# A change to a kernel

A Trainium2 kernel in raw Bass. Each change is traced through the code before it is run; then its result is given, and at the end why.

## The inputs

From the reference program:

~~~python
kernel_name = 'mk_seq_preln_d2_jaxref_r8_3d6d4e'
~~~

The reference program's inputs, by name, type and shape:

~~~text
L0_attn_x: float32 [1, 2048, 128]
L0_attn_w_qkv: float32 [384, 128]
L0_attn_w_proj: float32 [128, 128]
L0_attn_q_norm_w: float32 [8]
L0_attn_k_norm_w: float32 [8]
L0_ffn_w_freq_real: float32 [128, 128]
L0_ffn_w_freq_imag: float32 [128, 128]
L0_ffn_bias: float32 [128]
L1_attn_Wq: float32 [128, 128]
L1_attn_bq: float32 [128]
L1_attn_Wk: float32 [128, 128]
L1_attn_bk: float32 [128]
L1_attn_Wv: float32 [128, 128]
L1_attn_bv: float32 [128]
L1_attn_Wo: float32 [128, 128]
L1_attn_bo: float32 [128]
L1_attn_stdp: float32 [16]
L1_ffn_Wq: float32 [128, 2560]
L1_ffn_Wkv: float32 [128, 5120]
L1_ffn_Ws: float32 [128, 40]
L1_ffn_Wd: float32 [128, 40]
L1_ffn_Wo: float32 [64, 640]
~~~

## The kernel

This version passes the check below. Parts that the changes do not touch are left out, as marked.

~~~python
from contextlib import ExitStack
import numpy as np
import concourse.bass as bass
from concourse import mybir
F32 = mybir.dt.float32
F32R = mybir.dt.float32r
BF16 = mybir.dt.bfloat16
ALU = mybir.AluOpType
ACT = mybir.ActivationFunctionType
AX = mybir.AxisListType
P = 128
T = 2048
NT = T // P
D = 128
CH = 512
NC = T // CH
TPC = CH // P
H0, D0 = 16, 8
GH = 4
NG = H0 // GH
H1, E1, D1 = 8, 5, 64
TOP = 3
LN_EPS = 1e-5
RMS_EPS = 1e-6
NEG = -1e30
NP0, NP1 = 6, 5
NS = 2
NR = 2
LOW = -3e38
M1 = NT // 2
U1 = NC * M1
ACC = 6
RING0, RING1 = (4, 5, 7), (2, 3, 4, 5, 7)
# ... lines 34 to 36 left out
REST1 = (0.4, 0.55)
STAGE1 = (2.2, 3.0, 3.7)
MAX1 = 2.0
KEEP = {"pj": 28, "mix": 20, "lin": 14, "gates": 16, "end": 26}
def preparation0():
    out, late = [], None
    for g in range(NG):
        out += [(("stagek", g), 3), (("k", g, 0), 1), (("k", g, 1), 1)]
        if late:
            out.append((late, 1))
        out += [(("stageq", g), 3), (("q", g, 0), 1)]
        if g == 0:
            out += [(("rest", 0), 1), (("rest", 1), 1)]
        late = None
        for c in range(NC):
            if c + 1 < NC:
                out.append((("q", g, c + 1), 1))
            if c + 2 < NC:
                out.append((("k", g, c + 2), 1))
            items = []
            for i in range(TPC):
                for b in range(c + 1):
                    n = min(GH, TPC // (i + 1)) if b == c else 1
                    items += [(("max", g, c, i, b, h, n), 1) for h in range(0, GH, n)]
            if late:
                items.insert(5, (late, 1))
            out += items + [(("m", g, c), 0.5)]
            late = ("q2", g, c)
    return out + [(late, 1)]
# ... lines 66 to 80 left out
    at = lambda n: REST1[0] + REST1[1] * (n - TPC)
# ... lines 82 to 84 left out
        end = at(TPC * c + TPC - 1) + 0.2
        out += [(end + 1.2, hiq[c]), (end + 1.8, loq[c]), (end + 2.6, t[c][2])]
    return out
def preparation1():
    out = first_head()
    for h in range(H1):
        u = U1 * h
        first, last = PROJ1_SECOND if h == 1 else PROJ1
        start, step = u - U1 + first, (last - first) / NT
        if h:
            out += [(start - 1.6, ("w", h)), (start - 0.9, ("gate", h))]
            for n in range(NT):
                out += [(start + step * (n + j / 3), ("proj", h, n, j)) for j in range(3)]
            for c in range(NC):
                end = start + step * TPC * (c + 1)
                out += [(end + STAGE1[0], ("hik", h, c)), (end + STAGE1[0] + 0.01, ("hiq", h, c))]
                out += [(end + STAGE1[1], ("lok", h, c)), (end + STAGE1[1] + 0.01, ("loq", h, c))]
                out += [(end + STAGE1[2] + 0.3 * w, ("t", h, c, w)) for w in range(3)]
                if c % 2:
                    out.append((end + STAGE1[2] + 0.65, ("kd", h, c // 2)))
        for c in range(NC):
            if h == 0 and c == 0:
                continue
            end = u + M1 * c - MAX1
            start = end - M1 if c > 1 else u - MAX1 + 0.4 if c else u - U1 + last + STAGE1[2] + 0.9
            if h == 0 and c == 1:
                start, end = 5.0, end + 0.4
            if h == 0 and c == 2:
                start += 1.1
            pairs = [(h, TPC * c + i, p) for p in range(NC // 2) for i in range(TPC)]
            items = [("dif", *pairs[0])]
            for a, b in zip(pairs, pairs[1:] + [None]):
                items += [("dif", *b)] if b else []
                items.append(("max", *a))
            out += [(start + (end - start) * k / len(items), item) for k, item in enumerate(items)]
            out += [(end, ("m", h, c)), (end + 1.35, ("q2", h, c))]
    return sorted(out, key=lambda p: p[0])
def paced(preparation, units):
    places = {("q2", 0, c): MAX0[c] for c in range(NC)}
    places |= {("q2", g, NC - 1): units * g + MAX0[-1] for g in range(1, NG)}
    at, knots, costs = 0.0, [(0.0, -30.0)], []
    for step, cost in preparation:
        if step in places:
            knots.append((at, places[step]))
        costs.append(at)
        at += cost
    return [(float(np.interp(a, *zip(*knots))), step) for a, (step, _) in zip(costs, preparation)]
def merge(preparation, units, foreground):
    seq, i = [], 0
    for u in range(2 * units):
        while i < len(preparation) and preparation[i][0] < u / 2:
            seq.append(preparation[i][1])
            i += 1
        seq += foreground(u // 2, u % 2)
    assert i == len(preparation)
    return seq
class Ring:
    def __init__(self, banks, seq, by_dve, by_act):
        self.banks = banks
        self.turn, self.read, self.by_act, self.order = {}, {}, by_act, []
        counts = {True: 0, False: 0}
        for step in seq:
            if step[0] in by_dve + by_act:
                a = step[0] in by_act
                counts[a] += 1
                self.turn[step], self.read[step] = len(self.order), counts[a]
                self.order.append(step)
    def bank(self, step):
        return self.banks[self.turn[step] % len(self.banks)]
def build(nc, A):
    ctx = ExitStack()
    with ctx:
        def sem(name):
            return ctx.enter_context(nc.semaphore(name))
        def sbuf(stack, name, shape, dt=F32):
            return stack.enter_context(nc.sbuf_tensor(name, shape, dt))
        ps = ctx.enter_context(nc.psum_tensor("ps", [P, 8, CH], F32))
        x = sbuf(ctx, "x", [P, NT, D])
        ident = sbuf(ctx, "ident", [P, P])
# ... lines 164 to 174 left out
        sm = lambda name, shape, dt=F32: sbuf(small, name, shape, dt)
        wgate = sm("wgate", [P, 2, H1 * E1])
        wlin = sm("wlin", [P, 4, D])
        blin = sm("blin", [P, 3, D])
        bqcol = sm("bqcol", [P, 1])
        stdp = sm("stdp", [P, 3, H0])
        blockm = sm("blockm", [P, D])
        bd = sm("bd", [P, 2, D])
        bsum = sm("bsum", [P, H0])
        lden = sm("lden", [P, 2, TPC, H0])
        identr = sm("identr", [P, P], F32R)
        maskr = sm("maskr", [P, 2, P], F32R)
# ... lines 187 to 197 left out
        mix = s0("mix", [P, P])
# ... lines 199 to 217 left out
        xnT = s0("xnT", [P, T])
        linear = ExitStack()
        lt = sbuf(linear, "lt", [P, 2, 2, CH])
        aT = sbuf(linear, "aT", [P, T])
        a_n = sbuf(linear, "a_n", [P, NT, D])
# ... lines 223 to 225 left out
        qfT = sbuf(linear, "qfT", [P, T])
        kf = sbuf(linear, "kf", [P, NT, D])
        vf = sbuf(linear, "vf", [P, NT, D + 2])
# ... lines 229 to 275 left out
        s_load1 = sem("s_load1")
# ... lines 277 to 296 left out
        s_stagev = sem("s_stagev")
        s_turn0 = sem("s_turn0")
        s_read0d = sem("s_read0d")
        s_read0a = sem("s_read0a")
# ... lines 301 to 318 left out
        s_lin = sem("s_lin")
        s_lind = sem("s_lind")
        s_lina = sem("s_lina")
        s_lden = sem("s_lden")
        s_at = sem("s_at")
        s_aT = sem("s_aT")
        s_lq = sem("s_lq")
# ... lines 326 to 374 left out
        for c in range(NC):
# ... lines 376 to 380 left out
                if c == NC - 1 and kind in ("sd", "sd2"):
                    after0 += [(u + 2.0 + 1.6 * i, ("kv", b)) for b in ((0,) if kind == "sd" else (1, 2))]
            u += 1.8 + 1.6 * 9
            i = 3 * c
            for a, step in enumerate((("lin", i), ("lin", i + 1), ("ex", i), ("el", i), ("lin", i + 2), ("ex", i + 1),
                                      ("el", i + 1), ("ex", i + 2), ("el", i + 2))):
                after0.append((u + 0.8 * a, step))
            if c == NC - 1:
                after0.append((u + 3.3, ("keep", "lin")))
# ... lines 390 to 397 left out
        SEQ0 = merge(by_place(paced(preparation0(), 2 * N0) + after0), 2 * N0 * NG + 36, foreground0)
        NORM = {step: i for i, step in enumerate(
            [s for s in SEQ0 if s[0] in ("sd", "sd2")] + [("sd3", c) for c in range(NC)])}
        assert [s for s in SEQ0 if s[0] in ("pj", "mix")] == [
            ({"sd": "pj", "sd2": "mix"}[s[0]], s[1]) for s in NORM if s[0] != "sd3"]
        SEQ1 = merge(by_place(preparation1() + after1), U1 * H1 + 16, foreground1)
        ring0 = Ring(RING0, SEQ0, ("max", "F", "pj", "mix", "lin"), ("k", "q", "q2", "at", "lt", "lt2"))
        ring1 = Ring(RING1, SEQ1, ("proj", "max", "F", "y"), ("t", "dif", "q2", "zt"))
        PAIR1 = [step[1:] for step in SEQ1 if step[0] == "dif"]
        assert PAIR1 == [step[1:] for step in SEQ1 if step[0] == "max"]
        SLOT1 = {pair: i for i, pair in enumerate(PAIR1)}
        def wait_read(eng, ring, step):
            a, d = (s_read0a, s_read0d) if ring is ring0 else (s_read1a, s_read1d)
            eng.wait_ge(a if step[0] in ring.by_act else d, ring.read[step])
        def wait_turn(eng, ring, step):
            eng.wait_ge(s_turn0 if ring is ring0 else s_turn1, ring.turn[step] + 1)
        def diag(c, jt):
            return max(0, P * (jt - TPC * c))
        SUMS_DVE, SUMS_POOL = [], {}
        for step in SEQ1:
# ... lines 418 to 424 left out
        def wait_experts(eng, step):
            _, h, n, j = step
            if step in SUMS_DVE:
                eng.wait_ge(s_gaddv, SUMS_DVE.index(step) + 1)
            else:
                eng.wait_ge(s_gadd, SUMS_POOL[step if step in SUMS_POOL else ("proj", h, n, 2)])
        def wait_chunk_experts(eng, h, c, j):
            for n in (TPC * c + 2, TPC * c + 3):
                if n % 2 or ("proj", h, n, j) in SUMS_DVE:
                    wait_experts(eng, ("proj", h, n, j))
        def ranks(eng, order_after, hs, tiles):
            pairs = slice(2 * tiles.start, 2 * tiles.stop)
            rk = rank[:, pairs, hs, :]
            for r in range(1, E1):
                lo, hi = slice(0, E1 - r), slice(r, E1)
                b = beats[r][:, pairs, hs, :]
                order_after(eng.tensor_tensor(rk[:, :, :, lo], rk[:, :, :, lo], b, ALU.add))
                order_after(eng.tensor_tensor(rk[:, :, :, hi], rk[:, :, :, hi], b, ALU.subtract))
            return eng.tensor_scalar(topk[:].rearrange("p n a h e -> p (n a) h e")[:, pairs, hs, :], rk, TOP - 0.5, None,
                                     ALU.is_lt)
        first, rest = slice(0, GH), slice(GH, H0)
        def heads(i, hs):
            n = hs.stop - hs.start
            hh = slice(H0 * i + hs.start, H0 * i + hs.stop)
            a = qkv[:, :, 0:2 * D].rearrange("p n (h d) -> p n h d", d=D0)[:, :, hh, :]
            w = normw[:, i, :].unsqueeze(1).unsqueeze(1).to_broadcast([P, NT, n, D0])
            cos, sin = (rope[:, :, r, :].unsqueeze(2).to_broadcast([P, NT, n, D0 // 2]) for r in range(2))
            return a, ms[:, :, hh], tmp[:, :, hh, :], w, cos, sin
# ... lines 453 to 473 left out
        def by_expert(queue, eng, mc, i):
            h, c = mc // NC, mc % NC
            if i < TPC:
                n = TPC * c + i
                eng.tensor_tensor(onm[:, i] if h else z[:, n], on[:, i, :].unsqueeze(1).to_broadcast([P, E1, D1]),
                                  topk[:, n, 0, h, :].unsqueeze(2).to_broadcast([P, E1, D1]),
                                  ALU.mult).then_inc(s_onm, 1)
            if i and h:
                n = TPC * c + i - 1
                queue.wait_ge(s_onm, TPC * mc + i)
                eng.tensor_tensor(z[:, n], z[:, n], onm[:, i - 1], ALU.add).then_inc(s_z, 1)
# ... lines 485 to 527 left out
        def _(pe):
            def transpose_tiles(src, ready, count):
                for c in range(NC):
                    pe.wait_ge(ready, count(c))
                    for i in range(TPC):
                        n = TPC * c + i
                        mm = pe.transpose(ps[:, c, P * i:P * (i + 1)], src[:, n, :], ident[:])
                    mm.then_inc(s_tp, 1)
            pe.wait_ge(s_load, 16 * 12)
            transpose_tiles(xn, s_xn, lambda c: c + 1)
            for n in range(NT):
# ... lines 539 to 541 left out
                pe.matmul(ps[:, 4 + n % 4, 0:3 * D], xnT[:, P * n:P * (n + 1)], wqkv[:],
                          start=True, stop=True).then_inc(s_qkv, 1)
            pe.wait_ge(s_qkvev, NT)
            pe.wait_ge(s_const, 1)
            pe.matmul(ps[:, 0, 0:P], wfreq[:, 0, :], dft[:, 0, :], start=True, stop=False)
            pe.matmul(ps[:, 0, 0:P], wfreq[:, 1, :], dft[:, 1, :], start=False, stop=True)
            pe.matmul(ps[:, 1, 0:P], wfreq[:, 1, :], dft[:, 0, :], start=True, stop=False)
            pe.matmul(ps[:, 1, 0:P], wfreq[:, 0, :], ndft[:], start=False, stop=True).then_inc(s_mixw, 1)
            pe.wait_ge(s_mixc, 1)
            pe.matmul(ps[:, 2, 0:P], ab[:, 0, :], dft[:, 0, :], start=True, stop=False)
            pe.matmul(ps[:, 2, 0:P], ab[:, 1, :], ndft[:], start=False, stop=True).then_inc(s_mixw, 1)
            pe.wait_ge(s_mixc, 2)
            def take(ring, step):
                turn = ring.turn[step]
                if turn >= len(ring.banks):
                    wait_read(pe, ring, ring.order[turn - len(ring.banks)])
                return ring.bank(step)
            def chunk_transposes(ring, step, src, rows=P):
                b = take(ring, step)
                for i in range(TPC):
                    mm = pe.transpose(ps[0:rows, b, P * i:P * (i + 1)], src(i), ident[:])
                return mm
            def keep_clock(bank, kind):
                for _ in range(KEEP[kind]):
                    pe.transpose(ps[:, bank, 0:P], ident[:], ident[:])
            def key_values(c):
                pe.wait_ge(s_exp, 2 * N0 * NG)
                pe.wait_ge(s_lind, 3 * (c + 1))
                for n in range(TPC * c, TPC * (c + 1)):
                    mm = pe.matmul(ps[:, 0, 0:D + 2], kf[:, n, :], vf[:, n, :], start=n == 0, stop=n == NT - 1)
                return mm
            for step in SEQ0:
                kind = step[0]
                if kind == "k":
                    _, g, c = step
                    pe.wait_ge(s_stagek, g + 1)
                    chunk_transposes(ring0, step, lambda i: stagek[:, TPC * c + i, :, :].rearrange(
                        "p h r -> p (h r)")).then_inc(s_turn0, 1)
                elif kind in ("q", "q2"):
                    _, g, c = step
# ... lines 582 to 584 left out
                    chunk_transposes(ring0, step, lambda i: stageq[:, TPC * c + i, :, :].rearrange(
                        "p h r -> p (h r)")).then_inc(s_turn0, 1)
                elif kind == "max":
                    _, g, c, i, b, h, n = step
# ... lines 589 to 597 left out
                    if n > 1:
                        mm = pe.matmul(ps[:, bank, 0:w * n].rearrange("p (a k) -> p a k", a=n)[:, :, w - P:w], identr[:],
                                       maskr[:, 0, :].unsqueeze(1).to_broadcast([P, n, P]),
                                       start=False, stop=True, skip_group_check=True)
                    mm.then_inc(s_turn0, 1)
                elif kind == "S":
                    u = step[1]
# ... lines 605 to 618 left out
                elif kind == "V":
                    k = step[1]
                    g, (c, jt) = k // N0, STEPS0[k % N0]
                    off = diag(c, jt)
                    pe.wait_ge(s_stagev, g + 1)
                    pe.wait_ge(s_exp, 2 * k + 2)
                    if jt == 0 and g * NC + c:
# ... lines 626 to 632 left out
                elif kind == "F":
# ... lines 634 to 636 left out
                    chunk_transposes(ring0, step,
                                     lambda i: oT[:, m % 2, P * i:P * (i + 1)]).then_inc(s_turn0, 1)
                elif kind in ("at", "lt", "lt2"):
                    c = step[1]
                    if kind == "at":
                        wait_read(pe, ring0, ("F", NG - 1, c))
                    else:
                        pe.wait_ge(s_xn, NC + NORM["sd" if kind == "lt" else "sd2", c] + 1)
                    chunk_transposes(ring0, step, lambda i: xn[:, TPC * c + i, :]).then_inc(s_turn0, 1)
                elif kind == "lin":
                    i = step[1]
                    b = take(ring0, step)
                    wait_read(pe, ring0, ("lt2", i // 3))
                    pe.wait_ge(s_load1, 16 * 16)
                    if i % 3 == 0:
                        mm = pe.matmul(ps[:, b, :], wlin[:, 0, :], xnT[:, CH * (i // 3):CH * (i // 3 + 1)],
                                       start=True, stop=True)
                    else:
                        for a in range(2):
                            n = TPC * (i // 3) + 2 * (i % 3 - 1) + a
                            mm = pe.matmul(ps[:, b, 2 * D * a:2 * D * (a + 1)], xnT[:, P * n:P * (n + 1)],
                                           wlin[:, 1:3, :].rearrange("p a d -> p (a d)"), start=True, stop=True)
                    mm.then_inc(s_turn0, 1)
                elif kind == "kv":
                    key_values(step[1])
                elif kind == "keep":
                    keep_clock(1, step[1])
                elif kind in ("pj", "mix"):
                    c = step[1]
                    b = take(ring0, step)
                    wait_read(pe, ring0, ("at" if kind == "pj" else "lt", c))
                    for i in range(TPC):
                        n = TPC * c + i
                        mm = pe.matmul(ps[:, b, P * i:P * (i + 1)], xnT[:, P * n:P * (n + 1)],
                                       (wproj if kind == "pj" else mix)[:], start=True, stop=True)
                    mm.then_inc(s_turn0, 1)
            items = 3 * NC
            key_values(NC - 1).then_inc(s_lin, 1)
            pe.wait_ge(s_lind, items + 1)
            def numerators(c):
                if c >= 1:
                    pe.wait_ge(s_lden, c)
                for i in range(TPC):
                    n = TPC * c + i
                    pe.matmul(ps[:, c, P * i:P * (i + 1)], qfT[:, P * n:P * (n + 1)], bd[:, 0, :],
                              start=True, stop=True)
                    mm = pe.matmul(ps[:, 5, H0 * i:H0 * (i + 1)], qfT[:, P * n:P * (n + 1)], bsum[:],
                                   start=True, stop=True)
                mm.then_inc(s_lin, 1)
            def output(c):
                pe.wait_ge(s_lind, items + 2 + c)
                for i in range(TPC):
                    mm = pe.transpose(ps[:, c, P * i:P * (i + 1)], a_n[:, TPC * c + i, :], ident[:])
                mm.then_inc(s_at, 1)
                pe.wait_ge(s_aT, c + 1)
                if c >= 2:
                    pe.wait_ge(s_res, c - 1)
                for i in range(TPC):
                    n = TPC * c + i
                    mm = pe.matmul(ps[:, 6 + c % 2, P * i:P * (i + 1)], aT[:, P * n:P * (n + 1)], wlin[:, 3, :],
                                   start=True, stop=True)
                mm.then_inc(s_pj, 1)
            def transposes3(c):
                pe.wait_ge(s_xn, NC + NORM["sd3", c] + 1)
                for i in range(TPC):
                    mm = pe.transpose(ps[:, c, P * i:P * (i + 1)], xn[:, TPC * c + i, :], ident[:])
                mm.then_inc(s_tp, 1)
            def logits(c):
                pe.wait_ge(s_xnT, NC + c + 1)
                for i in range(TPC):
                    n = TPC * c + i
                    mm = pe.matmul(ps[:, 4 + c, 80 * i:80 * (i + 1)], xnT[:, P * n:P * (n + 1)],
                                   wgate[:, :, :].rearrange("p a f -> p (a f)"), start=True, stop=True)
                mm.then_inc(s_g1, 1)
# ... lines 711 to 715 left out
                if c >= 3:
                    transposes3(c - 3)
            logits(0)
            transposes3(2)
            logits(1)
            logits(2)
            transposes3(3)
            logits(3)
            pe.wait_ge(s_g2, NC)
            for step in SEQ1:
                kind = step[0]
                if kind == "proj":
# ... lines 728 to 733 left out
                    pe.matmul(o, xh[:, t], wl[:, j, :], start=False, stop=False)
                    pe.matmul(o, xl[:, t], wh[:, j, :], start=False, stop=True).then_inc(s_turn1, 1)
                elif kind == "t":
                    _, h, c, w = step
# ... lines 738 to 740 left out
                elif kind in ("dif", "max"):
# ... lines 742 to 750 left out
                    pe.matmul(ps[:, bank, :], q1T[h % 2][:, P * it:P * (it + 1)], keys,
                              start=True, stop=True).then_inc(s_turn1, 1)
                elif kind == "q2":
                    _, h, c = step
# ... lines 755 to 820 left out
        def _(act):
# ... lines 822 to 840 left out
            for step in SEQ0:
                kind = step[0]
                if kind in ("k", "q", "q2"):
# ... lines 844 to 848 left out
                    if kind == "k":
                        if g == 1:
                            act.wait_ge(s_pconst, 2)
                        for h in range(GH):
                            rows = slice(32 * h, 32 * h + 32)
                            ins = nc.scalar.activation(kM[g % 2][rows, h, CH * c:CH * (c + 1)], ps[rows, b, :],
                                                       ACT.Copy)
                        ins.then_inc(s_read0a, 1)
                    else:
                        nc.scalar.activation(qT[:, g % 2, CH * c:CH * (c + 1)], ps[:, b, :],
                                             ACT.Copy).then_inc(s_read0a, 1)
                elif kind == "S":
                    u = step[1]
# ... lines 862 to 868 left out
                elif kind == "O":
# ... lines 870 to 872 left out
                    if m >= 2:
                        wait_turn(act, ring0, ("F", (m - 2) // NC, (m - 2) % NC))
                    nc.scalar.activation(oT[:, m % 2, :], ps[:, ACC, :], ACT.Copy).then_inc(s_oT, 1)
                elif step == ("rest", 0):
                    act.wait_ge(s_ms, 2)
                    nc.scalar.activation(msg[:, :, :, GH:], msg[:, :, :, GH:], ACT.Sqrt, bias=eps[:, 1:2],
                                         scale=1.0 / D0).then_inc(s_rms, 1)
                elif kind in ("at", "lt", "lt2"):
                    c = step[1]
                    wait_turn(act, ring0, step)
                    nc.scalar.activation(xnT[:, CH * c:CH * (c + 1)], ps[:, ring0.bank(step), :],
                                         ACT.Copy).then_inc(s_read0a, 1)
                elif step == ("pj", NC - 1):
                    for i in range(2):
                        ins = nc.scalar.activation(k2T[i][D1:D1 + 1, :], ones[D1:D1 + 1, :].to_broadcast([1, T]), ACT.Copy)
                    ins.then_inc(s_row1, 1)
                elif kind == "ex":
                    i = step[1]
                    if i % 3 == 0:
                        wait_read(act, ring0, ("lin", i))
                    else:
                        act.wait_ge(s_lq, i - i // 3)
                    w = 2 * D if i % 3 else CH
                    nc.scalar.activation(lt[:, i % 2, 0, 0:w], lt[:, i % 2, 0, 0:w], ACT.Exp).then_inc(s_lina, 1)
            def cast_weights(h):
                act.wait_ge(s_w, 48 * (h + 1))
                for j in range(3):
                    if h:
                        wait_turn(act, ring1, ("proj", h - 1, NT - 1, j))
                    nc.scalar.activation(wh[:, j, :], wraw[:, j, :], ACT.Copy).then_inc(s_whi, 1)
            cast_weights(0)
            def tokens(c):
                act.wait_ge(s_tp, NC + c + 1)
                q = slice(CH * c, CH * (c + 1))
                nc.scalar.activation(xh[:, q], ps[:, c, :], ACT.Copy)
                nc.scalar.activation(xnT[:, q], ps[:, c, :], ACT.Copy).then_inc(s_xnT, 1)
            for c in range(NC + 1):
                if c < NC:
                    act.wait_ge(s_at, c + 1)
                    nc.scalar.activation(aT[:, CH * c:CH * (c + 1)], ps[:, c, :], ACT.Copy).then_inc(s_aT, 1)
                if c >= 3:
                    tokens(c - 3)
            def gate_exponents(c):
                act.wait_ge(s_g1, c + 1)
                nc.scalar.activation(gate[:, TPC * c:TPC * (c + 1)].rearrange("p n a h e -> p (n a h e)"),
                                     ps[:, 4 + c, 0:80 * TPC], ACT.Exp, scale=-1.0).then_inc(s_g2, 1)
            gate_exponents(0)
            tokens(2)
# ... lines 921 to 924 left out
            for step in SEQ1:
# ... lines 926 to 928 left out
                elif kind == "hik":
# ... lines 930 to 933 left out
                    nc.scalar.activation(sk1[:].rearrange("p n (a d) -> p n a d", a=2).bitcast(F32R),
                                         h_qk[:, 1, TPC * c:TPC * (c + 1), :].unsqueeze(2).to_broadcast([P, TPC, 2, D1]),
                                         ACT.Copy).then_inc(s_hik, 1)
                elif kind == "hiq":
                    _, h, c = step
# ... lines 939 to 941 left out
                    nc.scalar.activation(sq1[:, :, 0:D1].bitcast(F32R), h_qk[:, 0, TPC * c:TPC * (c + 1), :],
                                         ACT.Copy).then_inc(s_hiq, 1)
                elif kind == "t":
                    _, h, c, w = step
# ... lines 946 to 990 left out
        def _(dve):
            v = nc.vector
            order = [0]
            def link(ins):
                order[0] += 1
                ins.then_inc(s_dve, 1)
                dve.wait_ge(s_dve, order[0])
            def statistics(first, count):
                for n in range(first, first + count):
                    ins = v.bn_stats(stats[:, n, :], x[:, n, :])
                link(ins)
                for n in range(first, first + count):
                    ins = v.bn_aggr(meanvar[:, n, :], stats[:, n, :])
                ins.then_inc(s_mv, 1)
            def norm(first, count):
                for n in range(first, first + count):
                    ins = v.tensor_scalar(xn[:, n, :], x[:, n, :], meanvar[:, n, 0:1], rstd[:, n:n + 1],
                                          ALU.subtract, ALU.mult)
                    if n % TPC == TPC - 1:
                        ins.then_inc(s_xn, 1)
# ... lines 1011 to 1024 left out
            def squares(hs):
                for i in range(2):
                    a, _, t, _, _, _ = heads(i, hs)
                    ins = v.tensor_tensor(t, a, a, ALU.mult)
                link(ins)
                for i in range(2):
                    _, m, t, _, _, _ = heads(i, hs)
                    ins = v.tensor_reduce(m, t, AX.X, ALU.add)
                ins.then_inc(s_ms, 1)
# ... lines 1034 to 1041 left out
            for step in SEQ0:
# ... lines 1043 to 1071 left out
                elif kind == "max":
# ... lines 1073 to 1079 left out
                    else:
                        v.tensor_reduce(mxp[:, i, h:h + n, b], sc.rearrange("p (h k) -> p h k", h=n),
                                        AX.X, ALU.max).then_inc(s_read0d, 1)
                    last = step
                elif kind == "m":
                    _, g, c = step
                    wait_read(dve, ring0, last)
                    if g or c:
                        dve.wait_ge(s_m, NC * g + c)
                    link(v.tensor_reduce(mx[:], mxp[:, :, :, 0:c + 1], AX.X, ALU.max))
                    v.tensor_scalar(stageq[:, TPC * c:TPC * (c + 1), :, 24:25].bitcast(F32R), mx[:].unsqueeze(3),
                                    -1.0, None, ALU.mult).then_inc(s_m, 1)
                elif kind == "F":
                    _, g, c = step
# ... lines 1094 to 1099 left out
                    v.tensor_tensor(dst, o[:, :, :, 0:D0], rden[:].unsqueeze(3).to_broadcast([P, TPC, GH, D0]),
                                    ALU.mult).then_inc(s_read0d, 1)
                elif kind in ("pj", "mix"):
                    c = step[1]
# ... lines 1104 to 1107 left out
                    v.tensor_tensor(xc, ps[:, ring0.bank(step), :].rearrange("p (n d) -> p n d", n=TPC), xc,
                                    ALU.add).then_inc(s_read0d, 1)
                    wait_read(dve, ring0, step)
                    statistics(TPC * c, TPC)
                elif kind in ("ln", "ln2"):
                    c = step[1]
                    wait_read(dve, ring0, ("at" if kind == "ln" else "lt", c))
                    dve.wait_ge(s_rstd, NORM["sd" + kind[2:], c] + 1)
                    norm(TPC * c, TPC)
                elif kind == "lin":
                    i = step[1]
                    wait_turn(dve, ring0, step)
                    if i == 0:
                        dve.wait_ge(s_stagev, NG)
                        dve.wait_ge(s_sc, 2 * N0 * (NG - 1))
                        dve.wait_ge(s_load1, 16 * 16)
                        v.memset(vf[:, :, D:D + 1], 1.0)
                        v.memset(vf[:, :, D + 1:D + 2], 0.0)
                    if i >= 2:
                        dve.wait_ge(s_lind, i - 1)
                    b = ring0.bank(step)
                    if i % 3 == 0:
                        v.tensor_scalar(lt[:, i % 2, 0, :], ps[:, b, :], bqcol[:, 0:1], 0.0, ALU.add, ALU.min)
                        v.tensor_scalar(lt[:, i % 2, 1, :], ps[:, b, :], bqcol[:, 0:1], 0.0, ALU.add,
                                        ALU.max).then_inc(s_read0d, 1)
                        continue
                    n = TPC * (i // 3) + 2 * (i % 3 - 1)
                    kv = ps[:, b, :].rearrange("p (n a d) -> p n a d", n=2, a=2)
                    z0, z1 = (lt[:, i % 2, a, 0:2 * D].rearrange("p (n d) -> p n d", n=2) for a in range(2))
                    bk, bv = (blin[:, a, :].unsqueeze(1).to_broadcast([P, 2, D]) for a in range(2))
                    v.tensor_tensor(z1, kv[:, :, 0, :], bk, ALU.add)
                    v.tensor_tensor(vf[:, n:n + 2, 0:D], kv[:, :, 1, :], bv, ALU.add).then_inc(s_read0d, 1)
                    wait_read(dve, ring0, step)
                    link(v.tensor_scalar(z0, z1, 0.0, None, ALU.min))
                    v.tensor_scalar(z1, z1, 0.0, None, ALU.max).then_inc(s_lq, 1)
                elif kind == "el":
                    i = step[1]
                    dve.wait_ge(s_lina, i + 2)
                    if i % 3 == 0:
                        wait_read(dve, ring0, ("lin", i))
                        c = i // 3
                        out, z0, z1 = qfT[:, CH * c:CH * (c + 1)], lt[:, i % 2, 0, :], lt[:, i % 2, 1, :]
                    else:
                        dve.wait_ge(s_lq, i - i // 3)
                        n = TPC * (i // 3) + 2 * (i % 3 - 1)
                        out = kf[:, n:n + 2, :]
                        z0, z1 = (lt[:, i % 2, a, 0:2 * D].rearrange("p (n d) -> p n d", n=2) for a in range(2))
                    v.tensor_tensor(out, z0, z1, ALU.add).then_inc(s_lind, 1)
            link(v.tensor_scalar(stdp[:, 1, :], stdp[:, 1, :], 1.0, None, ALU.add))
            link(v.reciprocal(stdp[:, 2, :], stdp[:, 1, :]))
            link(v.tensor_tensor(bd[:, 1, :].rearrange("p (h d) -> p h d", d=D0),
                                 blockm[:].rearrange("p (h d) -> p h d", d=D0),
                                 stdp[:, 2, :].unsqueeze(2).to_broadcast([P, H0, D0]), ALU.mult))
            items = 3 * NC
            dve.wait_ge(s_lin, 1)
            v.tensor_tensor(bd[:, 0, :], ps[:, 0, 0:D], bd[:, 1, :], ALU.mult)
            v.tensor_scalar(bsum[:], blockm[:].rearrange("p (h d) -> p h d", d=D0)[:, :, 0], ps[:, 0, D:D + 1], None,
                            ALU.mult).then_inc(s_lind, 1)
            dve.wait_ge(s_lind, items + 1)
            def quotients(c):
                dve.wait_ge(s_lin, 2 + c)
                ld = lden[:, c % 2]
                v.tensor_scalar(ld, ps[:, 5, 0:TPC * H0].rearrange("p (n h) -> p n h", n=TPC), 1e-6, None,
                                ALU.add).then_inc(s_lden, 1)
                dve.wait_ge(s_lden, c + 1)
                link(v.reciprocal(ld, ld))
                v.tensor_tensor(a_n[:, TPC * c:TPC * (c + 1), :].rearrange("p n (h d) -> p n h d", d=D0),
                                ps[:, c, :].rearrange("p (n h d) -> p n h d", n=TPC, h=H0),
                                ld.unsqueeze(3).to_broadcast([P, TPC, H0, D0]), ALU.mult).then_inc(s_lind, 1)
            def residual(c):
                dve.wait_ge(s_pj, c + 1)
                dve.wait_ge(s_bo, c + 1)
                xc = x[:, TPC * c:TPC * (c + 1), :]
                ins = v.tensor_tensor(xc, ps[:, 6 + c % 2, :].rearrange("p (n d) -> p n d", n=TPC), xc, ALU.add)
                ins.then_inc(s_res, 1)
                dve.wait_ge(s_res, c + 1)
                statistics(TPC * c, TPC)
# ... lines 1185 to 1193 left out
            norm(TPC * (NC - 1), TPC)
            def gates(h, tiles):
                cols = gate[:, tiles, :, h, :]
                link(v.reciprocal(cols, cols))
                link(v.tensor_tensor(cols, cols, topk[:, tiles, :, h, :], ALU.mult))
            def sum_experts(step):
                _, h, n, j = step
                wait_read(dve, ring1, step)
                v.tensor_reduce(h_qk[:, j, n, :], gt[:, n % 2, j].rearrange("p e d -> p d e"), AX.X,
                                ALU.add).then_inc(s_gaddv, 1)
            def beaten(hs, tiles):
                link(v.tensor_scalar(gate[:, tiles, :, hs, :], gate[:, tiles, :, hs, :], 1.0, None, ALU.add))
                pairs = slice(2 * tiles.start, 2 * tiles.stop)
                g = gate[:].rearrange("p n a h e -> p (n a) h e")[:, pairs, hs, :]
                for r in range(1, E1):
                    ins = v.tensor_tensor(beats[r][:, pairs, hs, :], g[:, :, :, r:E1], g[:, :, :, 0:E1 - r], ALU.is_lt)
                return ins
# ... lines 1211 to 1306 left out
            def link(ins):
                order[0] += 1
                ins.then_inc(s_pool, 1)
                pool.wait_ge(s_pool, order[0])
# ... lines 1311 to 1319 left out
            def deviation(step):
                tiles = slice(TPC * step[1], TPC * (step[1] + 1))
                pool.wait_ge(s_mv, 2 + NORM[step])
                link(g_.tensor_scalar(rstd[:, tiles], meanvar[:, tiles, 1], LN_EPS, None, ALU.add))
                g_.tensor_tensor(rstd[:, tiles], rstd[:, tiles], power[:], ALU.pow).then_inc(s_rstd, 1)
# ... lines 1325 to 1355 left out
            def split_weights(h):
                for j in range(3):
                    pool.wait_ge(s_whi, 3 * h + j + 1)
                    g_.tensor_tensor(wl[:, j, :], wraw[:, j, :], wh[:, j, :].bitcast(F32),
                                     ALU.subtract).then_inc(s_wh, 1)
# ... lines 1361 to 1420 left out
_INPUTS = {
# ... lines 1422 to 1426 left out
_TRANSPOSED = {"wqkvT": "L0_attn_w_qkv", "wprojT": "L0_attn_w_proj", "lWq": "L1_attn_Wq", "lWk": "L1_attn_Wk",
# ... lines 1428 to 1442 left out
def kernel(**inputs):
# ... lines 1444 to 1452 left out
    aps = {k: nc.dram_tensor(f"in_{k}", a.shape, mybir.dt.from_np(a.dtype), kind="ExternalInput").ap()
           for k, a in arrays.items()}
    aps["out"] = nc.dram_tensor("out_0", (T, D), F32, kind="ExternalOutput").ap()
# ... lines 1456 to 1459 left out
~~~

## The check

Each version is built for the chip and then run in the instruction-level simulator with its race detector on. The run must end, and the outputs must be finite and agree with the reference within bounds. A version can fail by a data race, a semaphore race, a deadlock, NaN or inf, wrong values, a read of memory that it has not written, or a refusal by the build. The simulator fills memory that was never written with NaN and refuses most reads of bytes that still belong to an earlier tile. The race detector takes semaphore waits and drains, with what follows from them, as order. Queue order serves between TensorE's matmuls and transposes, except in the row-tile case below; on another engine it does not order a compute instruction's write after an earlier compute instruction's read, whatever the distance. It also counts as data races, when nothing orders them, two engines on one PSUM bank and 32-partition quadrant, reads included; two matmuls from different row tiles of one tiling mode into one bank and quadrant; and two Pool instructions in which different Q7 cores both read or both write the same 16 partitions, the cores being counted from each operand's start partition. A wait on an engine's compute instruction covers its earlier compute instructions. Most reads of SBUF or PSUM bytes last written under another tensor's name are refused, padding included.

## Change 1, to the kernel above

~~~diff
--- before.py
+++ after.py
@@ -37,7 +37,7 @@
 REST1 = (0.4, 0.55)
 STAGE1 = (2.2, 3.0, 3.7)
 MAX1 = 2.0
-KEEP = {"pj": 28, "mix": 20, "lin": 14, "gates": 16, "end": 26}
+KEEP = {"pj": 28, "mix": 20, "lin": 14, "norm2": 8, "norm3": 6, "gates": 16, "end": 18}
 def preparation0():
     out, late = [], None
     for g in range(NG):
@@ -179,8 +179,7 @@
         bqcol = sm("bqcol", [P, 1])
         stdp = sm("stdp", [P, 3, H0])
         blockm = sm("blockm", [P, D])
-        bd = sm("bd", [P, 2, D])
-        bsum = sm("bsum", [P, H0])
+        bd = sm("bd", [P, 2, H0, D0 + 1])
         lden = sm("lden", [P, 2, TPC, H0])
         identr = sm("identr", [P, P], F32R)
         maskr = sm("maskr", [P, 2, P], F32R)
@@ -319,7 +318,6 @@
         s_lin = sem("s_lin")
         s_lind = sem("s_lind")
         s_lina = sem("s_lina")
-        s_lden = sem("s_lden")
         s_at = sem("s_at")
         s_aT = sem("s_aT")
         s_lq = sem("s_lq")
@@ -381,9 +379,10 @@
                 if c == NC - 1 and kind in ("sd", "sd2"):
                     after0 += [(u + 2.0 + 1.6 * i, ("kv", b)) for b in ((0,) if kind == "sd" else (1, 2))]
             u += 1.8 + 1.6 * 9
-            i = 3 * c
-            for a, step in enumerate((("lin", i), ("lin", i + 1), ("ex", i), ("el", i), ("lin", i + 2), ("ex", i + 1),
-                                      ("el", i + 1), ("ex", i + 2), ("el", i + 2))):
+            parts = ((("linq", c), ("lin", c, 1), ("el", c, 0), ("lin", c, 2), ("ex", c, 1), ("el", c, 1), ("ex", c, 2),
+                      ("el", c, 2)) if c < NC - 1 else
+                     (("lin", c, 1), ("lin", c, 2), ("el", c, 1), ("linq", c), ("el", c, 2), ("el", c, 0)))
+            for a, step in enumerate(parts):
                 after0.append((u + 0.8 * a, step))
             if c == NC - 1:
                 after0.append((u + 3.3, ("keep", "lin")))
@@ -401,7 +400,7 @@
         assert [s for s in SEQ0 if s[0] in ("pj", "mix")] == [
             ({"sd": "pj", "sd2": "mix"}[s[0]], s[1]) for s in NORM if s[0] != "sd3"]
         SEQ1 = merge(by_place(preparation1() + after1), U1 * H1 + 16, foreground1)
-        ring0 = Ring(RING0, SEQ0, ("max", "F", "pj", "mix", "lin"), ("k", "q", "q2", "at", "lt", "lt2"))
+        ring0 = Ring(RING0, SEQ0, ("max", "F", "pj", "mix", "lin"), ("k", "q", "q2", "at", "lt", "lt2", "linq"))
         ring1 = Ring(RING1, SEQ1, ("proj", "max", "F", "y"), ("t", "dif", "q2", "zt"))
         PAIR1 = [step[1:] for step in SEQ1 if step[0] == "dif"]
         assert PAIR1 == [step[1:] for step in SEQ1 if step[0] == "max"]
@@ -411,6 +410,8 @@
             eng.wait_ge(a if step[0] in ring.by_act else d, ring.read[step])
         def wait_turn(eng, ring, step):
             eng.wait_ge(s_turn0 if ring is ring0 else s_turn1, ring.turn[step] + 1)
+        def place(c, part):
+            return 3 * c + (part if c < NC - 1 else (part - 1) % 3)
         def diag(c, jt):
             return max(0, P * (jt - TPC * c))
         SUMS_DVE, SUMS_POOL = [], {}
@@ -566,8 +567,11 @@
                     pe.transpose(ps[:, bank, 0:P], ident[:], ident[:])
             def key_values(c):
                 pe.wait_ge(s_exp, 2 * N0 * NG)
-                pe.wait_ge(s_lind, 3 * (c + 1))
+                if c < NC - 1:
+                    pe.wait_ge(s_lind, 3 * (c + 1))
                 for n in range(TPC * c, TPC * (c + 1)):
+                    if c == NC - 1 and n % 2 == 0:
+                        pe.wait_ge(s_lind, place(c, 1 + n % TPC // 2) + 1)
                     mm = pe.matmul(ps[:, 0, 0:D + 2], kf[:, n, :], vf[:, n, :], start=n == 0, stop=n == NT - 1)
                 return mm
             for step in SEQ0:
@@ -643,19 +647,29 @@
                     else:
                         pe.wait_ge(s_xn, NC + NORM["sd" if kind == "lt" else "sd2", c] + 1)
                     chunk_transposes(ring0, step, lambda i: xn[:, TPC * c + i, :]).then_inc(s_turn0, 1)
+                elif kind == "linq":
+                    c = step[1]
+                    b = take(ring0, step)
+                    wait_read(pe, ring0, ("lt2", c))
+                    pe.wait_ge(s_load1, 16 * 16)
+                    pe.matmul(ps[:, b, :], wlin[:, 0, :], xnT[:, CH * c:CH * (c + 1)],
+                              start=True, stop=True).then_inc(s_turn0, 1)
                 elif kind == "lin":
-                    i = step[1]
+                    _, c, part = step
                     b = take(ring0, step)
-                    wait_read(pe, ring0, ("lt2", i // 3))
                     pe.wait_ge(s_load1, 16 * 16)
-                    if i % 3 == 0:
-                        mm = pe.matmul(ps[:, b, :], wlin[:, 0, :], xnT[:, CH * (i // 3):CH * (i // 3 + 1)],
-                                       start=True, stop=True)
-                    else:
+                    last = c == NC - 1
+                    out = [ps[:, b, 2 * D * a:2 * D * (a + 1)] for a in range(2)]
+                    if last:
                         for a in range(2):
-                            n = TPC * (i // 3) + 2 * (i % 3 - 1) + a
-                            mm = pe.matmul(ps[:, b, 2 * D * a:2 * D * (a + 1)], xnT[:, P * n:P * (n + 1)],
-                                           wlin[:, 1:3, :].rearrange("p a d -> p (a d)"), start=True, stop=True)
+                            pe.matmul(out[a], ident[:], blin[:, 0:2, :].rearrange("p a d -> p (a d)"),
+                                      start=True, stop=False, skip_group_check=True)
+                    wait_read(pe, ring0, ("lt2", c))
+                    for a in range(2):
+                        n = TPC * c + 2 * (part - 1) + a
+                        mm = pe.matmul(out[a], xnT[:, P * n:P * (n + 1)],
+                                       wlin[:, 1:3, :].rearrange("p a d -> p (a d)"), start=not last, stop=True,
+                                       skip_group_check=last)
                     mm.then_inc(s_turn0, 1)
                 elif kind == "kv":
                     key_values(step[1])
@@ -674,19 +688,16 @@
             key_values(NC - 1).then_inc(s_lin, 1)
             pe.wait_ge(s_lind, items + 1)
             def numerators(c):
-                if c >= 1:
-                    pe.wait_ge(s_lden, c)
+                w = H0 * (D0 + 1)
                 for i in range(TPC):
                     n = TPC * c + i
-                    pe.matmul(ps[:, c, P * i:P * (i + 1)], qfT[:, P * n:P * (n + 1)], bd[:, 0, :],
-                              start=True, stop=True)
-                    mm = pe.matmul(ps[:, 5, H0 * i:H0 * (i + 1)], qfT[:, P * n:P * (n + 1)], bsum[:],
-                                   start=True, stop=True)
+                    mm = pe.matmul(ps[:, 2 * (c % 2) + i // 2, w * (i % 2):w * (i % 2 + 1)], qfT[:, P * n:P * (n + 1)],
+                                   bd[:, 0].rearrange("p h r -> p (h r)"), start=True, stop=True)
                 mm.then_inc(s_lin, 1)
             def output(c):
                 pe.wait_ge(s_lind, items + 2 + c)
                 for i in range(TPC):
-                    mm = pe.transpose(ps[:, c, P * i:P * (i + 1)], a_n[:, TPC * c + i, :], ident[:])
+                    mm = pe.transpose(ps[:, 4 + c % 2, P * i:P * (i + 1)], a_n[:, TPC * c + i, :], ident[:])
                 mm.then_inc(s_at, 1)
                 pe.wait_ge(s_aT, c + 1)
                 if c >= 2:
@@ -716,8 +727,10 @@
                 if c >= 3:
                     transposes3(c - 3)
             logits(0)
+            keep_clock(3, "norm2")
             transposes3(2)
             logits(1)
+            keep_clock(3, "norm3")
             logits(2)
             transposes3(3)
             logits(3)
@@ -886,14 +899,34 @@
                     for i in range(2):
                         ins = nc.scalar.activation(k2T[i][D1:D1 + 1, :], ones[D1:D1 + 1, :].to_broadcast([1, T]), ACT.Copy)
                     ins.then_inc(s_row1, 1)
+                elif kind == "linq":
+                    c = step[1]
+                    i = place(c, 0)
+                    wait_turn(act, ring0, step)
+                    if c == 0:
+                        act.wait_ge(s_stagev, NG)
+                        act.wait_ge(s_load1, 16 * 16)
+                    else:
+                        act.wait_ge(s_lind, i - 1)
+                    b = ring0.bank(step)
+                    nc.scalar.activation(lt[:, i % 2, 0, :], ps[:, b, :], ACT.Exp, bias=bqcol[:, 0:1]).then_inc(s_lina, 1)
+                    nc.scalar.activation(lt[:, i % 2, 1, :], ps[:, b, :], ACT.Relu,
+                                         bias=bqcol[:, 0:1]).then_inc(s_read0a, 1)
+                elif kind == "lin" and step[1] == NC - 1:
+                    _, c, part = step
+                    i = place(c, part)
+                    wait_turn(act, ring0, step)
+                    act.wait_ge(s_lind, i - 1)
+                    keys = ps[:, ring0.bank(step), :].rearrange("p (n a d) -> p n a d", n=2, a=2)[:, :, 0, :]
+                    z0, z1 = (lt[:, i % 2, a, 0:2 * D].rearrange("p (n d) -> p n d", n=2) for a in range(2))
+                    nc.scalar.activation(z0, keys, ACT.Exp)
+                    nc.scalar.activation(z1, keys, ACT.Relu).then_inc(s_lina, 1)
                 elif kind == "ex":
-                    i = step[1]
-                    if i % 3 == 0:
-                        wait_read(act, ring0, ("lin", i))
-                    else:
-                        act.wait_ge(s_lq, i - i // 3)
-                    w = 2 * D if i % 3 else CH
-                    nc.scalar.activation(lt[:, i % 2, 0, 0:w], lt[:, i % 2, 0, 0:w], ACT.Exp).then_inc(s_lina, 1)
+                    _, c, part = step
+                    i = place(c, part)
+                    act.wait_ge(s_lq, 2 * c + part)
+                    nc.scalar.activation(lt[:, i % 2, 0, 0:2 * D], lt[:, i % 2, 0, 0:2 * D],
+                                         ACT.Exp).then_inc(s_lina, 1)
             def cast_weights(h):
                 act.wait_ge(s_w, 48 * (h + 1))
                 for j in range(3):
@@ -909,7 +942,7 @@
             for c in range(NC + 1):
                 if c < NC:
                     act.wait_ge(s_at, c + 1)
-                    nc.scalar.activation(aT[:, CH * c:CH * (c + 1)], ps[:, c, :], ACT.Copy).then_inc(s_aT, 1)
+                    nc.scalar.activation(aT[:, CH * c:CH * (c + 1)], ps[:, 4 + c % 2, :], ACT.Copy).then_inc(s_aT, 1)
                 if c >= 3:
                     tokens(c - 3)
             def gate_exponents(c):
@@ -1115,24 +1148,22 @@
                     dve.wait_ge(s_rstd, NORM["sd" + kind[2:], c] + 1)
                     norm(TPC * c, TPC)
                 elif kind == "lin":
-                    i = step[1]
+                    _, c, part = step
+                    i = place(c, part)
                     wait_turn(dve, ring0, step)
-                    if i == 0:
+                    if i == 1:
                         dve.wait_ge(s_stagev, NG)
                         dve.wait_ge(s_sc, 2 * N0 * (NG - 1))
                         dve.wait_ge(s_load1, 16 * 16)
                         v.memset(vf[:, :, D:D + 1], 1.0)
                         v.memset(vf[:, :, D + 1:D + 2], 0.0)
+                    n = TPC * c + 2 * (part - 1)
+                    kv = ps[:, ring0.bank(step), :].rearrange("p (n a d) -> p n a d", n=2, a=2)
+                    if c == NC - 1:
+                        v.tensor_copy(vf[:, n:n + 2, 0:D], kv[:, :, 1, :]).then_inc(s_read0d, 1)
+                        continue
                     if i >= 2:
                         dve.wait_ge(s_lind, i - 1)
-                    b = ring0.bank(step)
-                    if i % 3 == 0:
-                        v.tensor_scalar(lt[:, i % 2, 0, :], ps[:, b, :], bqcol[:, 0:1], 0.0, ALU.add, ALU.min)
-                        v.tensor_scalar(lt[:, i % 2, 1, :], ps[:, b, :], bqcol[:, 0:1], 0.0, ALU.add,
-                                        ALU.max).then_inc(s_read0d, 1)
-                        continue
-                    n = TPC * (i // 3) + 2 * (i % 3 - 1)
-                    kv = ps[:, b, :].rearrange("p (n a d) -> p n a d", n=2, a=2)
                     z0, z1 = (lt[:, i % 2, a, 0:2 * D].rearrange("p (n d) -> p n d", n=2) for a in range(2))
                     bk, bv = (blin[:, a, :].unsqueeze(1).to_broadcast([P, 2, D]) for a in range(2))
                     v.tensor_tensor(z1, kv[:, :, 0, :], bk, ALU.add)
@@ -1141,39 +1172,42 @@
                     link(v.tensor_scalar(z0, z1, 0.0, None, ALU.min))
                     v.tensor_scalar(z1, z1, 0.0, None, ALU.max).then_inc(s_lq, 1)
                 elif kind == "el":
-                    i = step[1]
+                    _, c, part = step
+                    i = place(c, part)
                     dve.wait_ge(s_lina, i + 2)
-                    if i % 3 == 0:
-                        wait_read(dve, ring0, ("lin", i))
-                        c = i // 3
-                        out, z0, z1 = qfT[:, CH * c:CH * (c + 1)], lt[:, i % 2, 0, :], lt[:, i % 2, 1, :]
-                    else:
-                        dve.wait_ge(s_lq, i - i // 3)
-                        n = TPC * (i // 3) + 2 * (i % 3 - 1)
+                    if part:
+                        n = TPC * c + 2 * (part - 1)
                         out = kf[:, n:n + 2, :]
                         z0, z1 = (lt[:, i % 2, a, 0:2 * D].rearrange("p (n d) -> p n d", n=2) for a in range(2))
-                    v.tensor_tensor(out, z0, z1, ALU.add).then_inc(s_lind, 1)
-            link(v.tensor_scalar(stdp[:, 1, :], stdp[:, 1, :], 1.0, None, ALU.add))
-            link(v.reciprocal(stdp[:, 2, :], stdp[:, 1, :]))
-            link(v.tensor_tensor(bd[:, 1, :].rearrange("p (h d) -> p h d", d=D0),
-                                 blockm[:].rearrange("p (h d) -> p h d", d=D0),
-                                 stdp[:, 2, :].unsqueeze(2).to_broadcast([P, H0, D0]), ALU.mult))
+                    else:
+                        wait_read(dve, ring0, ("linq", c))
+                        out, z0, z1 = qfT[:, CH * c:CH * (c + 1)], lt[:, i % 2, 0, :], lt[:, i % 2, 1, :]
+                    if part and c < NC - 1:
+                        dve.wait_ge(s_lq, 2 * c + part)
+                        v.tensor_tensor(out, z0, z1, ALU.add).then_inc(s_lind, 1)
+                    else:
+                        v.scalar_tensor_tensor(out, z0, 1.0, z1, ALU.min, ALU.add).then_inc(s_lind, 1)
+                    if i == 2:
+                        link(v.tensor_scalar(stdp[:, 1, :], stdp[:, 1, :], 1.0, None, ALU.add))
+                        link(v.reciprocal(stdp[:, 2, :], stdp[:, 1, :]))
+                        link(v.tensor_tensor(bd[:, 1, :, 0:D0], blockm[:].rearrange("p (h d) -> p h d", d=D0),
+                                             stdp[:, 2, :].unsqueeze(2).to_broadcast([P, H0, D0]), ALU.mult))
             items = 3 * NC
             dve.wait_ge(s_lin, 1)
-            v.tensor_tensor(bd[:, 0, :], ps[:, 0, 0:D], bd[:, 1, :], ALU.mult)
-            v.tensor_scalar(bsum[:], blockm[:].rearrange("p (h d) -> p h d", d=D0)[:, :, 0], ps[:, 0, D:D + 1], None,
-                            ALU.mult).then_inc(s_lind, 1)
+            v.tensor_tensor(bd[:, 0, :, 0:D0], ps[:, 0, 0:D].rearrange("p (h d) -> p h d", d=D0), bd[:, 1, :, 0:D0],
+                            ALU.mult)
+            v.tensor_scalar(bd[:, 0, :, D0], blockm[:].rearrange("p (h d) -> p h d", d=D0)[:, :, 0],
+                            ps[:, 0, D:D + 1], None, ALU.mult).then_inc(s_lind, 1)
             dve.wait_ge(s_lind, items + 1)
             def quotients(c):
                 dve.wait_ge(s_lin, 2 + c)
-                ld = lden[:, c % 2]
-                v.tensor_scalar(ld, ps[:, 5, 0:TPC * H0].rearrange("p (n h) -> p n h", n=TPC), 1e-6, None,
-                                ALU.add).then_inc(s_lden, 1)
-                dve.wait_ge(s_lden, c + 1)
+                ld = lden[:, c % 2].rearrange("p (b n) h -> p b (n h)", b=2)
+                o = ps[:, 2 * (c % 2):2 * (c % 2) + 2, 0:2 * H0 * (D0 + 1)].rearrange("p b (m r) -> p b m r", r=D0 + 1)
+                link(v.tensor_scalar(ld, o[:, :, :, D0], 1e-6, None, ALU.add))
                 link(v.reciprocal(ld, ld))
-                v.tensor_tensor(a_n[:, TPC * c:TPC * (c + 1), :].rearrange("p n (h d) -> p n h d", d=D0),
-                                ps[:, c, :].rearrange("p (n h d) -> p n h d", n=TPC, h=H0),
-                                ld.unsqueeze(3).to_broadcast([P, TPC, H0, D0]), ALU.mult).then_inc(s_lind, 1)
+                v.tensor_tensor(a_n[:, TPC * c:TPC * (c + 1), :].rearrange("p (b n) (h d) -> p b (n h) d", b=2, d=D0),
+                                o[:, :, :, 0:D0], ld.unsqueeze(3).to_broadcast([P, 2, 2 * H0, D0]),
+                                ALU.mult).then_inc(s_lind, 1)
             def residual(c):
                 dve.wait_ge(s_pj, c + 1)
                 dve.wait_ge(s_bo, c + 1)
~~~

### Trace

1. Hunks in order.
   - `KEEP`: adds norm2 and norm3, end becomes 18.
   - `bd`: becomes [P,2,16,9]; `bsum` and `s_lden` go.
   - `after0`: a `parts` list, with ("linq", c) and, for chunk 3, the order lin(3,1), lin(3,2), el(3,1), linq 3, el(3,2), el(3,0).
   - `ring0`: "linq" joins the ACT-read kinds.
   - `place(c, part)`: new numbering for `lt` slots, `s_lind` and `s_lina`.
   - `key_values`: split waits for chunk 3.
   - PE `linq`/`lin`: the chunk 3 bias goes through `ident` matmuls.
   - `numerators`/`output`: banks 2*(c%2)+i//2 and 4+c%2.
   - `keep_clock(3, ...)`: two new calls.
   - ACT: `linq`, chunk 3 `lin`, `ex`, and the `aT` source bank.
   - DVE: `lin`, `el`, the `stdp` lines, `bd`, `quotients`.

2. Do the counts match? `place` gives 3c+part for c<3, and for c=3 part 1→9, part 2→10, part 0→11. The `el` order in `parts` is the same, so `s_lind` rises by one per place and reaches 12, then 13 with the `bd` product. `s_lina` rises once per place: on the Exp of `linq`, on `ex`, and on the Relu of chunk 3 `lin`. `el` waits for i+2, as the unchanged text did, so one earlier increment lies in left-out lines. `s_lq` rises twice per chunk for c<3, and the wait 2c+part gives 1,2,3,4,5,6. The counts close.

3. Are the `lt` slots safe? Place i uses slot i%2, and its writer waits for `s_lind` i-1, which means place i-2 is consumed. `linq` 1 (i=3) waits for 2; chunk 3 part 1 (i=9) waits for 8; `linq` 3 (i=11) waits for 10. On DVE, i=1 has no wait but is slot 1's first use, and i=2 waits for 1. At `linq` 0, ACT drops the `s_sc` wait for `lt`'s first write; the lines that would show what ACT has already waited for (its "S" steps) are left out, so this point is not decided. `vf` is still set by memset ahead of its first data write, under `if i == 1`.

4. Is the ELU rewrite right? exp(x) capped at 1 plus relu(x) equals exp(min(x,0)) plus max(x,0), so `scalar_tensor_tensor(out, z0, 1.0, z1, ALU.min, ALU.add)` computes the old value. For chunk 3 the keys must already hold their bias in PSUM, which leads to the next step.

5. Does the PSUM bias survive? For lin(3,1), `out[0]` is columns 0:256 and `out[1]` columns 256:512 of one 2 KiB bank. Both `pe.matmul(out[a], ident[:], blin..., start=True, stop=False` run first. The Trainium skill's page on PSUM states that a `first_mm` matmul clears the written bits of the whole bank on its quadrants, not just of its columns. The a=1 start therefore clears the bits that a=0 set. The following `start=not last` (False) product into `out[0]` finds clear bits and overwrites the bias. `out[1]` accumulates properly. Tiles 12 and 14 thus lose their key and value bias. The result is wrong wherever `blin` is non-zero; its data is in left-out lines, so the size of the error is not shown.

6. Who reads the chunk 3 `lin` bank? PE ends with one `mm.then_inc(s_turn0, 1)`. Two engines then take it up:
   - DVE: `wait_turn(dve, ring0, step)`, then `v.tensor_copy(vf[:, n:n + 2, 0:D], kv[:, :, 1, :]).then_inc(s_read0d, 1)`.
   - ACT: `wait_turn(act, ring0, step)`, `act.wait_ge(s_lind, i - 1)`, then Exp and Relu from `keys`, the `[:, :, 0, :]` half of the same bank.

   The columns are disjoint, but the bank is one and all 128 partitions are used by both. Is there an order between them?

7. ACT side: for lin(3,1), i=9 and the wait is `s_lind` ≥ 8. The eighth increment is el(2,1). On DVE the copy for lin(3,1) stands after el(2,2), the ninth, so a value of 8 says nothing about the copy. For lin(3,2), i=10 and the wait is 9, again el(2,2), before both copies. ACT waits on no `s_read0d` value here.

8. DVE side: the last `s_lina` wait before the copies is in el(2,2), i=8, for 10. That is ex(2,2), before ACT's chunk 3 reads, which raise the count to 11 and 12. el(3,1), which waits for 11, comes after both copies in `parts`. So for each of the two steps the DVE read and the ACT reads share only a predecessor, the PE matmul. The Trainium skill's PSUM page says that ScalarE-read with VectorE-read on one bank and quadrant raises `PSUM_COLLISION`, even at disjoint columns. The check counts exactly this as a data race, reads included.

9. Could the ring hide a further one? `s_read0d` covers only the DVE read of these banks, but the ring's tail is lin(3,1), lin(3,2), linq 3 over three banks, so neither `lin` bank is taken again in `SEQ0`. Later `output` writes banks 4 and 5 after `s_lind` ≥ 14, past every `el`, hence past ACT's reads through `s_lina`.

10. Other `linq` reads: ACT alone reads that bank, Exp then Relu, and the Relu carries `s_read0a`. `el(c, 0)` waits for both. No collision there.

11. Tail banks: `numerators` uses 0,1 for even chunks and 2,3 for odd, 288 columns each, within 512. Reuse by chunk 2 needs quotients(0) read; the loop placing `numerators` against `output` is left out, so this is not decided. `aT` reads 4+c%2 and `output(c)` waits for `s_aT` c+1 before the next. `keep_clock(3, "norm2")` follows the wait of output(3) for quotients(3), and nothing else reads bank 3 until transposes3(3).

12. `quotients` operands: `o[:, :, :, D0]` is [P,2,32] against `ld` [P,2,32], and the product has one PSUM input. `bd[:, 0]` is fully written (0:8 and column 8) before `s_lind` 13. These are legal and initialised.

13. Ranking: the unordered ACT and DVE reads of one bank in lin(3,1) and lin(3,2) hold on every schedule and are met while the program runs. The lost bias of step 5 could only show in the comparison afterwards. The forecast is a data race by PSUM bank conflict.

Verdict before the run: it fails with a data race (chance of passing: 4 in 100).

### Result

The version failed with a data race.

~~~text
PsumBankConflict: PSUM bank conflict (core 0): Activation READ(ps) and the earlier DVE READ(ps) both use PSUM bank 7, partitions 0-31, and nothing orders them: the earlier instruction is DVE instruction #1008 and engine Activation is only synchronized with DVE instructions through #1007.
Prior Instruction I-20979 : DVE TensorCopy wait:S[s_turn0]>=654 out=[dt.float32@vf_set+1560:[[2080, 128], [130, 2], [1, 128]]] in=[dt.float32@ps_set+3712:[[4096, 128], [256, 2], [1, 128]]]  update:S[s_read0d]++1
Current Instruction I-16225 : ACT Activation wait:S[s_lind]>=8 out=[dt.float32@lt_set+1024:[[2048, 128], [1, 256]]] in=[dt.float32@ps_set+3584:[[4096, 128], [256, 2], [1, 128]], 0, 1, 0] func=ActivationFunctionType.Exp 
~~~

## Trying a fix

Steps 6 to 8 found this fault: DVE's `TensorCopy` (`s_turn0` >= 654, instruction #1008) and ACT's Exp (`s_lind` >= 8, DVE known only through #1007) read bank 7. ACT must wait for the copy's `s_read0d`; step 5's lost bias is mended too.

~~~diff
--- before.py
+++ after.py
@@ -662,7 +662,7 @@
                     out = [ps[:, b, 2 * D * a:2 * D * (a + 1)] for a in range(2)]
                     if last:
-                        for a in range(2):
-                            pe.matmul(out[a], ident[:], blin[:, 0:2, :].rearrange("p a d -> p (a d)"),
-                                      start=True, stop=False, skip_group_check=True)
+                        pe.matmul(ps[:, b, :].rearrange("p (a k) -> p a k", a=2), ident[:],
+                                  blin[:, 0:2, :].rearrange("p a d -> p (a d)").unsqueeze(1).to_broadcast([P, 2, 2 * D]),
+                                  start=True, stop=False, skip_group_check=True)
                     wait_read(pe, ring0, ("lt2", c))
                     for a in range(2):
@@ -917,4 +917,5 @@
                     i = place(c, part)
                     wait_turn(act, ring0, step)
+                    wait_read(act, ring0, step)
                     act.wait_ge(s_lind, i - 1)
                     keys = ps[:, ring0.bank(step), :].rearrange("p (n a d) -> p n a d", n=2, a=2)[:, :, 0, :]
~~~

ACT's Exp and Relu now follow the DVE copy in both chunk 3 `lin` steps. The copies wait on no later ACT read, since `el(3,1)` stands after them, so no cycle closes. One bias matmul over all 512 columns sets every written bit before the products accumulate. The risk left is a second fault in the tail banks, where the loop around `numerators` is left out; passing is more likely than not. Chance of passing: 77 in 100.

The patched version passed the check.

The pass confirms that the `s_read0d` wait orders the reads in both chunk 3 `lin` steps. The patch cures this, giving up an overlap that one bank and quadrant cannot hold; the patched version was not run on a chip. "ACT must wait for the copy's `s_read0d`" is too strong: the copy could instead wait for `s_lina` at `i + 2`. No run tested the bias hunk alone, so no run shows that it was needed for a pass; step 5 gives the reason for it.

## Why change 1 failed

The message reports ACT and DVE reads of bank 7, on one quadrant, with nothing to order them. By the Trainium skill's PSUM page, a ScalarE read and a VectorE read of one bank and quadrant at the same time collide, disjoint columns included, and colliding reads mostly return wrong data. A run on the chip would meet this when the reads overlap. In the kernel before the change DVE alone read each `lin` bank.

The trace in hindsight. The forecast was right. Steps 6 to 8 decided it, with the right waits: 8 for lin(3,1), 9 for lin(3,2), and 10 as DVE's last. The message confirms lin(3,1); lin(3,2) follows by the same lines, not named.

Step 5's second fault stands in the failing version; the patched version replaces the two bias matmuls by one over the whole bank. Its numerical effect was not run by itself.

Step 3 (`linq` 0 without the `s_sc` wait) and step 11 (`numerators` reuse of banks) rested on left-out lines. The patched version keeps those lines, so its pass settles both for the checker only. Step 2 inferred from the wait for `i + 2` that an earlier `s_lina` increment stands in left-out lines.

To carry over. When a change lets two of TensorE, ScalarE and VectorE access the same quadrant of one PSUM bank, reads included, check that waits, direct or through another engine, order the accesses of the two. A matmul that both wait for gives no order between them, and disjoint columns do not help.
